# A change to a kernel

A Trainium2 kernel in raw Bass. Each change is traced through the code before it is run; then its result is given, and at the end why.

## The inputs

From the reference program:

~~~python
kernel_name = 'mk_hybrid_d1_jaxref_r8_d0d799'
~~~

The reference program's inputs, by name, type and shape:

~~~text
L0_attn_a_x: float32 [4, 512, 256]
L0_attn_a_Wq_sem: float32 [128, 256]
L0_attn_a_Wk_sem: float32 [128, 256]
L0_attn_a_Wq_geo: float32 [128, 256]
L0_attn_a_Wk_geo: float32 [128, 256]
L0_attn_a_Wv: float32 [256, 256]
L0_attn_a_Wo: float32 [256, 256]
L0_attn_b_Wqg: float32 [256, 3072]
L0_attn_b_Wkv: float32 [256, 3072]
L0_attn_b_Wo: float32 [2048, 256]
L0_attn_b_ls_iaw: float32 [16]
L0_attn_b_ls_hws: float32 [16]
L0_ffn_w1: float32 [704, 256]
L0_ffn_w2: float32 [704, 256]
L0_ffn_w3: float32 [256, 704]
~~~

## The kernel

This version passes the check below. Parts that the changes do not touch are left out, as marked.

~~~python
from contextlib import ExitStack
import concourse.bass as bass
from concourse import mybir
F32 = mybir.dt.float32
F32R = mybir.dt.float32r
BF16 = mybir.dt.bfloat16
F16 = mybir.dt.float16
ALU = mybir.AluOpType
ACT = mybir.ActivationFunctionType
AX = mybir.AxisListType
P = 128
B, S, DM = 4, 512, 256
TOK = B * S
NT = TOK // P
TB = S // P
KD = DM // P
H = 16
DH = 16
NG = B * H // 4
# ... lines 20 to 29 left out
def at(start, n):
    return slice(start, start + n) if isinstance(start, int) else bass.ds(start, n)
def known(v):
    return isinstance(v, int)
# ... lines 34 to 39 left out
def ffn_batches(first, u, batch, loop):
    batch(first, 0, u, ln=u + 1)
    if first:
        with loop(1, B - 1) as b:
            batch(first + b, b, u + b, ln=u + b + 1)
        batch(first + B - 1, B - 1, u + B - 1)
# ... lines 46 to 49 left out
def program(nc, x, consts, wqk, wv, wo_a, w12, w3, wb, wo_b, ls, out, stop=9):
# ... lines 51 to 54 left out
    with ctx:
# ... lines 56 to 60 left out
        xT_hi = sb("xT_hi", [P, KD, TOK], F32R)
        xT_lo = sb("xT_lo", [P, KD, TOK], F32R)
# ... lines 63 to 70 left out
        ident, mask32, sel, ones = (cst[:, i, :] for i in range(4))
# ... lines 72 to 79 left out
        xn = sb("xn", [P, TB, DM])
        ident_h = sb("ident_h", [P, P], F16)
        ls_sb = sb("ls_sb", [P, 2, H])
        head = sb("head", [P, 4, H])
# ... lines 84 to 118 left out
        wob = sb("wob", [P, H, DM])
        wb_raw = sb("wb_raw", [P, KD, HW])
        wob_hi = sb("wob_hi", [P, H, DM], F32R)
        wob_lo = sb("wob_lo", [P, H, DM], F32R)
        bias = sb("bias", [P, TB])
        sq = sb("sq", [P, TB, 2 * DV])
        ss = sb("ss", [P, 3 * TB])
        rs = sb("rs", [P, 3 * TB])
        sa2 = sb("sa2", [P, TB])
        ra = sb("ra", [P, TB])
        qk = sb("qk", [P, TB, 2, DK])
        qk16 = sb("qk16", [P, TB, 6, DK], F16)
        kqT = [sb(f"kqT{i}", [P, 2, S], F16) for i in range(2)]
        qlT = [sb(f"qlT{i}", [P, S], F16) for i in range(2)]
        vn = [sb(f"vn{i}", [P, TB, DV]) for i in range(2)]
        relu = sb("relu", [P, 2, S])
        attn = sb("attn", [P, TB, S])
        silu = sb("silu", [P, S])
        gate = [sb(f"gate{i}", [P, S]) for i in range(2)]
        agg2 = sb("agg2", [P, S])
        gated = sb("gated", [P, S])
        gated_hi = sb("gated_hi", [P, S], F32R)
        gated_lo = sb("gated_lo", [P, S], F32R)
        norm = sb("norm", [P, 3, TB])
        fsig = sb("fsig", [P, 2, S])
# ... lines 144 to 149 stand in the diff
            "const_in", "trig_in", "wqk_in", "wv_in", "woa_in", "ffn_in"))
        x_in = [sem(f"x_in{b}") for b in range(B)]
        half_set, bf_const, wa_hi, wa_lo = (sem(n) for n in ("half_set", "bf_const", "wa_hi", "wa_lo"))
        as_done, as_tot, tot_out, thr_set, below_set, wq_set = (sem(n) for n in (
            "as_done", "as_tot", "tot_out", "thr_set", "below_set", "wq_set"))
        ln_stats, ln_mv, ln_eps, ln_rstd, ln_nmr, ln_xn, ln_tp, ln_hi, ln_lo = (sem(n) for n in (
            "ln_stats", "ln_mv", "ln_eps", "ln_rstd", "ln_nmr", "ln_xn", "ln_tp", "ln_hi", "ln_lo"))
        pj_mm, pj_sem, pj_t, pj_rot, pj_p1, pj_r1, pj_p2, pj_p3, v_mm, v_out = (sem(n) for n in (
            "pj_mm", "pj_sem", "pj_t", "pj_rot", "pj_p1", "pj_r1", "pj_p2", "pj_p3", "v_mm", "v_out"))
        pj_out = [sem(f"pj_out{i}") for i in range(2)]
        ks_ones, vg_pad, vg_set, stack_in = (sem(n) for n in ("ks_ones", "vg_pad", "vg_set", "stack_in"))
        p1_mm, p1_red, m_split, m_tr, m_copied, m_out, m_in = (sem(n) for n in (
            "p1_mm", "p1_red", "m_split", "m_tr", "m_copied", "m_out", "m_in"))
        p2_mm, p2_exp, pv_mm, ot_copied, den_mm, den_out, den_in, den_inv, inv_out, inv_in, inv_mm, rwide_set, ao_set, oa_mm, x_a = (sem(n) for n in (
            "p2_mm", "p2_exp", "pv_mm", "ot_copied", "den_mm", "den_out", "den_in", "den_inv", "inv_out", "inv_in", "inv_mm", "rwide_set", "ao_set", "oa_mm", "x_a"))
        y_out = sem("y_out")
        m3_zero = sem("m3_zero")
        up_mm, sig_set, hid_set, hi_set, lo_set, dn_mm, x_f = (sem(n) for n in (
            "up_mm", "sig_set", "hid_set", "hi_set", "lo_set", "dn_mm", "x_f"))
        wob_in, wob_high, wob_low, wb_in, ls_in, ra_set, ls_exp, r_set, wb_hi, wb_lo = (sem(n) for n in (
            "wob_in", "wob_high", "wob_low", "wb_in", "ls_in", "ra_set", "ls_exp", "r_set", "wb_hi", "wb_lo"))
# ... lines 171 to 174 left out
        sim_mm, relu_set, attn_set, av_mm, agg2_set, gated_set, ghi_set, glo_set, ssum_mm, ssum_out = (sem(n) for n in (
            "sim_mm", "relu_set", "attn_set", "av_mm", "agg2_set", "gated_set", "ghi_set", "glo_set", "ssum_mm", "ssum_out"))
        red_set0, bias_set = sem("kq_red_set"), sem("bias_set")
        norm_set, tanh_set, factor_set, ob_mm, x_b = (sem(n) for n in (
            "norm_set", "tanh_set", "factor_set", "ob_mm", "x_b"))
# ... lines 180 to 184 left out
        LN_BANKS = [5, 6]
# ... lines 186 to 189 left out
        def _(sp):
# ... lines 191 to 217 left out
            def load_stack(k):
# ... lines 219 to 224 left out
                for s, dst, which in ((0, qs, (0, 0, 1, 0, 2, 1)), (1, ks, (0, 1, 0, 2, 0, 1))):
                    for slot, a in enumerate(which):
                        src = scratch[s, a].rearrange("(r h) t -> r h t", h=H)
                        sp.dma_start(dst[slot * DH:(slot + 1) * DH, at(slot_at, 1), :, :].rearrange("p r g t -> p (r g) t"),
                                     src[:, at(head_at, 4), at(token_at, S)]).then_inc(stack_in, 16)
            def move_max(k):
# ... lines 231 to 233 left out
                for a in range(MROWS):
                    if a == 1 and (not known(k) or k >= 1):
                        sp.wait_ge(m_in, read)
                    sp.dma_start(mscratch[at(half_at, 1), a, :].rearrange("o (r c) -> (o r) c", c=P),
                                 mT[a * 16:(a + 1) * 16, :]).then_inc(m_out, 16)
                sp.wait_ge(m_out, written)
                sp.dma_start(qs[KROWS:KROWS + MROWS, at(slot_at, 1), :, :].rearrange("p r g t -> p (r g t)"),
                             mscratch[at(half_at, 1), :, :].rearrange("o a n -> (o a) n")).then_inc(m_in, 16)
# ... lines 242 to 253 left out
            with sp.Fori(1, NG - 3) as k:
# ... lines 255 to 261 left out
            def load_head(h):
                if not known(h) or h:
                    sp.wait_ge(wb_lo, h)
                sp.dma_start(wb_raw[:, :, :], wb[:, at(h, 1), :].rearrange("(k p) o c -> p k (o c)", p=P)).then_inc(wb_in, 16)
            if stop >= 3:
                load_head(0)
                with sp.Fori(1, H) as h:
# ... lines 269 to 273 left out
            elif stop == 3:
                sp.wait_ge(x_b, 2 * B * H)
# ... lines 276 to 284 left out
        def _(pool):
# ... lines 286 to 292 left out
            def ln_rstd_of(u):
                pool.wait_ge(ln_mv, TB * (u + 1))
                pool.tensor_tensor(lnw[:, 0, :], mv[:, :, 1], eps[:, :], ALU.add).then_inc(ln_eps, 1)
                pool.wait_ge(ln_eps, u + 1)
                pool.tensor_tensor(lnw[:, 1, :], lnw[:, 0, :], neghalf[:, 0:TB], ALU.pow).then_inc(ln_rstd, 1)
            pool.wait_ge(half_set, 2)
            for u in range(B):
                ln_rstd_of(u)
# ... lines 301 to 313 left out
            def fill_vg(k, i):
                if not known(k) or k >= 2:
                    pool.wait_ge(pv_mm, k - 1)
                pool.tensor_copy(vg[i][:, :, :, 0:DH],
                                 v_all[:, at(k, 1), :, :].rearrange("p o j (g d) -> p (o j) g d", g=4)).then_inc(vg_set, 1)
            fill_vg(0, 0)
            fill_vg(1, 1)
            with pool.Fori(1, NG // 2) as j:
                fill_vg(2 * j, 0)
                fill_vg(2 * j + 1, 1)
            def low_weights(h):
                two = at(h, 2)
                pool.wait_ge(wob_high, 4)
                pool.tensor_tensor(wob_lo[:, two, :], wob[:, two, :], wob_hi[:, two, :].bitcast(F32), ALU.subtract).then_inc(wob_low, 1)
            ln_rstd_of(B)
            with pool.Fori(B + 1, 3 * B) as u:
                ln_rstd_of(u)
                low_weights(2 * (u - B - 1))
            low_weights(H - 2)
            if stop >= 3:
                def inverse_norms(v):
                    pool.wait_ge(ss_set, v + 1)
                    if not known(v) or v >= 1:
                        pool.wait_ge(vn_set, v)
                    pool.tensor_tensor(rs[:, :], ss[:, :], neghalf[:, 0:3 * TB], ALU.pow).then_inc(rs_set, 1)
                def inverse_aggregate(v):
                    pool.wait_ge(ssum_out, v + 1)
                    if not known(v) or v >= 1:
                        pool.wait_ge(factor_set, v)
                    pool.tensor_tensor(ra[:, :], sa2[:, :], neghalf[:, 0:TB], ALU.pow).then_inc(ra_set, 1)
                def gated_low(v):
                    pool.wait_ge(ghi_set, v + 1)
                    if not known(v) or v >= 1:
                        pool.wait_ge(ob_mm, 2 * v)
                    pool.tensor_tensor(gated_lo[:, :], gated[:, :], gated_hi[:, :].bitcast(F32), ALU.subtract).then_inc(glo_set, 1)
                inverse_norms(0)
                inverse_norms(1)
                gated_low(0)
                inverse_aggregate(0)
                inverse_norms(2)
                with pool.Fori(2, B * H - 1) as u:
                    gated_low(u - 1)
# ... lines 356 to 365 stand in the diff
            act.preload_act_table(ACT.Exp)
            act.wait_ge(const_in, 16)
            act.activation(ident_b[:, :], ident, ACT.Copy).then_inc(bf_const, 1)
            act.activation(mask_b[:, :], mask32, ACT.Copy).then_inc(bf_const, 1)
            act.activation(ident_h[:, :], ident, ACT.Copy).then_inc(bf_const, 1)
            act.wait_ge(wqk_in, 16)
            act.activation(big_hi[:, :], wqk_raw, ACT.Copy).then_inc(wa_hi, 1)
            act.wait_ge(wv_in, 16)
            act.activation(wv_hi[:, :, :].rearrange("p k c -> p (k c)"), wv_raw, ACT.Copy).then_inc(wa_hi, 1)
# ... lines 375 to 381 stand in the diff
            for b in range(B - 1):
                ln_high(b, b)
            act.wait_ge(ffn_in, 3 * 16)
            sum_weights(0)
            sum_weights(1)
            ln_high(B - 1, B - 1)
            sum_weights(2)
            def parts_act(b):
                for s in range(2):
                    n = 2 * b + s
                    act.wait_ge(pj_mm, 3 * n + 1)
                    if not known(b) or b >= 1:
                        act.wait_ge(pj_p3, n - 1)
                    act.activation(rot[:, s, 0], bank[2 + 3 * s][:, :], ACT.Copy).then_inc(pj_sem, 1)
                    act.wait_ge(pj_rot, n + 1)
                    act.wait_ge(pj_sem, n + 1)
                    if not known(b) or b >= 1:
                        act.wait_ge(pj_out[s], b * 3 * 16)
                    act.activation(parts[:, s, 0], rot[:, s], ACT.Copy).then_inc(pj_p1, 1)
                    act.wait_ge(pj_r1, n + 1)
                    act.activation(parts[:, s, 1], rot[:, s], ACT.Copy).then_inc(pj_p2, 1)
            parts_act(0)
            act.wait_ge(as_tot, 1)
            act.activation(total[:, :], bank[1][:, 0:3], ACT.Copy).then_inc(tot_out, 1)
            with act.Fori(1, B) as b:
                parts_act(b)
            def values_out(tiles):
                for t in tiles:
                    act.wait_ge(v_mm, t + 1)
                    act.activation(v_all[:, t // TB * 4:t // TB * 4 + 4, t % TB, :],
                                   bank[V_BANKS[t % 2]][:, 0:DM].rearrange("p (g c) -> p g c", g=4), ACT.Copy).then_inc(v_out, 1)
            def ot_out(k, i):
# ... lines 414 to 416 left out
                act.activation(OTs[:, i], bank[5][:, :], ACT.Copy).then_inc(ot_copied, 1)
# ... lines 418 to 425 left out
            def max_out(k):
# ... lines 427 to 429 left out
                act.activation(mT[:, :], bank[7].bitcast(BF16)[0:MROWS * 16, 0:P], ACT.Copy).then_inc(m_copied, 1)
# ... lines 431 to 444 left out
            def act_group(k, i, between=None):
# ... lines 446 to 449 left out
                if between:
                    between()
# ... lines 452 to 463 left out
            with act.Fori(2, NG // 2 - 1) as j:
# ... lines 465 to 472 left out
            def ffn_high(f, n):
                act.wait_ge(hid_set, n + 1)
                if not known(n) or n >= 3:
                    act.wait_ge(dn_mm, n - 2)
                act.activation(big_hi[:, (f % 3) * S:(f % 3 + 1) * S], hid[:, f % 2], ACT.Copy).then_inc(hi_set, 1)
            def ffn_act(v, b, own, ln=None, last=None):
                for f in range(NF):
                    n = NF * v + f
                    act.wait_ge(up_mm, 2 * n + 1)
                    if not known(n) or n >= 2:
                        act.wait_ge(hid_set, n - 1)
                    act.activation(fsig[:, f % 2], bank[f % 2][:, :], ACT.Sigmoid).then_inc(sig_set, 1)
                    if f or not known(b) or b:
                        ffn_high((f - 1) % NF, n - 1)
                    if known(v) and v == 0 and f >= 2:
                        four = slice(4 * (f - 2), 4 * (f - 1))
                        act.wait_ge(wob_in, 16)
                        act.activation(wob_hi[:, four, :], wob[:, four, :], ACT.Copy).then_inc(wob_high, 1)
                    if ln is not None and f == 3:
                        ln_high(ln, b + 1)
                    if last is not None and f == 5:
                        ln_high(last, b - 1)
# ... lines 495 to 507 stand in the diff
                    act.wait_ge(sim_mm, n + 1)
                    if not known(n) or n >= 2:
                        act.wait_ge(attn_set, n - 1)
                    act.activation(relu[:, j % 2], bank[3 + j % 2], ACT.Relu, bias=bias[:, b:b + 1]).then_inc(relu_set, 1)
                if prv:
                    act.wait_ge(av_mm, u)
                    if not known(u) or u >= 2:
                        act.wait_ge(ssum_mm, u - 1)
                    act.activation(agg2[:, :], bank[5], ACT.Square).then_inc(agg2_set, 1)
                    act.wait_ge(gated_set, u)
                    if not known(u) or u >= 2:
                        act.wait_ge(ob_mm, 2 * (u - 1))
                    act.activation(gated_hi[:, :], gated[:, :], ACT.Copy).then_inc(ghi_set, 1)
                if nxt:
                    act.wait_ge(kqv_mm, u + 2)
                    if not known(u) or u >= 0:
                        act.wait_ge(red_set, u + 1)
                    act.activation(sq[:, :, :].rearrange("p t c -> p (t c)"), psum[:, 0:1024], ACT.Square).then_inc(sq_set, 1)
                if cur:
                    act.wait_ge(tr_mm, u + 1)
                    if not known(u) or u >= 2:
                        act.wait_ge(sim_mm, 4 * (u - 1))
                    act.activation(kqT[p][:, :, :].rearrange("p a t -> p (a t)"), bank[7].bitcast(F16), ACT.Copy).then_inc(tr_out, 1)
                    act.wait_ge(trl_mm, u + 1)
                    act.activation(qlT[p][:, :], bank[4].bitcast(F16)[:, 0:S], ACT.Copy).then_inc(trl_out, 1)
                if prv:
                    act.wait_ge(norm_set, u)
                    act.activation(norm[:, 1, :], norm[:, 0, :], ACT.Tanh).then_inc(tanh_set, 1)
                if nxt:
                    act.wait_ge(gate_mm, u + 2)
                    act.activation(silu[:, :], bank[2], ACT.Silu).then_inc(silu_set, 1)
                if cur:
# ... lines 540 to 542 left out
                if nxt:
# ... lines 544 to 547 left out
                if split:
                    head_high(h + 1)
                if cur:
                    scores_relu(2)
                    scores_relu(3)
                if between:
                    between()
                if nxt:
                    act.wait_ge(qk_set, u + 2)
                    if not known(u) or u >= 0:
                        act.wait_ge(trl_mm, u + 1)
                    act.activation(qk16[:, :, 0:4:2, :], qk[:, :, :, :], ACT.Copy).then_inc(q_hi, 1)
            def head_high(h):
                act.wait_ge(wb_in, 16 * (h + 1))
                if not known(h) or h >= 1:
                    act.wait_ge(gate_mm, B * h)
                act.activation(big_hi[:, 0:KD * HW], wb_raw[:, :, :].rearrange("p k c -> p (k c)"),
                               ACT.Copy).then_inc(wb_hi, 1)
            if stop >= 3:
                act.wait_ge(r_set, 3)
                act.wait_ge(dn_mm, NF * B)
                head_high(0)
                act.preload_act_table(ACT.Silu)
                att_act(-1, 3, True, False, False, False, between=lambda: ln_high(3 * B - 1, B - 1))
                for b in range(B):
                    att_act(0, b, True, True, b > 0, b == 2)
                with act.Fori(1, H - 1) as h:
# ... lines 575 to 584 stand in the diff
            dve.memset(m3[:, :], 0.0).then_inc(m3_zero, 1)
            def ln_stat(u, b):
                for t in range(TB):
                    dve.bn_stats(stats[:, t, :], xres[:, at(b * TB + t, 1), :].rearrange("p o c -> p (o c)")).then_inc(ln_stats, 1)
                dve.wait_ge(ln_stats, TB * (u + 1))
                if not known(u):
                    dve.memset(hold[:, :], 0.0)
                for t in range(TB):
                    dve.bn_aggr(mv[:, t, :], stats[:, t, :]).then_inc(ln_mv, 1)
            def ln_norm(u, b):
                dve.wait_ge(ln_rstd, u + 1)
                dve.scalar_tensor_tensor(lnw[:, 2, :], mv[:, :, 0], -1.0, lnw[:, 1, :], ALU.mult, ALU.mult).then_inc(ln_nmr, 1)
                dve.wait_ge(ln_nmr, u + 1)
                if not known(u) or u >= 1:
                    dve.wait_ge(ln_tp, 2 * u)
                for t in range(TB):
                    dve.tensor_scalar(xn[:, t, :], xres[:, at(b * TB + t, 1), :].rearrange("p o c -> p (o c)"),
                                      lnw[:, 1, t:t + 1], lnw[:, 2, t:t + 1], ALU.mult, ALU.add).then_inc(ln_xn, 1)
# ... lines 603 to 609 stand in the diff
                dve.tensor_tensor(big_lo[:, :], wqk_raw, big_hi[:, :].bitcast(F32), ALU.subtract).then_inc(wa_lo, 1)
                dve.wait_ge(wa_hi, 2)
                dve.tensor_tensor(wv_lo[:, :, :].rearrange("p k c -> p (k c)"), wv_raw,
                                  wv_hi[:, :, :].rearrange("p k c -> p (k c)").bitcast(F32), ALU.subtract).then_inc(wa_lo, 1)
            dve.wait_ge(x_in[0], 16)
            ln_stat(0, 0)
            for b in range(B):
                ln_norm(b, b)
                if b < B - 1:
                    dve.wait_ge(x_in[b + 1], 16)
                    ln_stat(b + 1, b + 1)
                if b == 0:
                    weights_low()
                ln_low(b, b)
            dve.wait_ge(trig_in, 16)
            def third_part(n, s):
                dve.wait_ge(pj_p2, n + 1)
                dve.tensor_tensor(parts[:, s, 2], rot[:, s], parts[:, s, 1], ALU.subtract).then_inc(pj_p3, 1)
            def rope_and_parts(b):
                for s in range(2):
                    n = 2 * b + s
# ... lines 631 to 647 left out
            with dve.Fori(2, B) as b:
# ... lines 649 to 688 left out
            def add_out(k, r):
# ... lines 690 to 692 left out
                rows = xres[:, at((k // 4) * TB + 2 * r, 2), :]
# ... lines 694 to 719 left out
            with dve.Fori(2, NG // 2 - 1) as j:
                dve_group(2 * j, 0)
                dve_group(2 * j + 1, 1)
            dve_group(NG - 2, NG % 2)
            ln_stat(B, 0)
            dve_group(NG - 1, (NG - 1) % 2)
            ln_norm(B, 0)
            invert_wide(NG - 2)
            dve_group(NG, NG % 2)
            normalise(NG - 2, NG % 2)
            invert_wide(NG - 1)
            ln_low(B, 0)
            add_out(NG - 2, 0)
            add_out(NG - 2, 1)
            normalise(NG - 1, (NG - 1) % 2)
            def ffn_low(f, n):
                dve.wait_ge(hi_set, n + 1)
                dve.tensor_tensor(big_lo[:, (f % 3) * S:(f % 3 + 1) * S], hid[:, f % 2],
                                  big_hi[:, (f % 3) * S:(f % 3 + 1) * S].bitcast(F32), ALU.subtract).then_inc(lo_set, 1)
            def ffn_add(v, b):
                dve.wait_ge(dn_mm, NF * (v + 1))
                for r in range(2):
# ... lines 742 to 747 stand in the diff
                    n = NF * v + f
                    dve.wait_ge(sig_set, n + 1)
                    dve.wait_ge(up_mm, 2 * n + 2)
                    if not known(n) or n >= 2:
                        dve.wait_ge(lo_set, n - 1)
# ... lines 753 to 758 stand in the diff
                        add_out(NG - 1, 0)
                        add_out(NG - 1, 1)
                        dve.wait_ge(x_a, 2 * NG)
                    if ln is not None and f == 2:
                        ln_norm(ln, b + 1)
                    if last is not None and f == 2:
                        dve.wait_ge(x_f, 2 * v)
                        dve.memset(hold[:, :], 0.0)
                        ln_stat(last, b - 1)
                    if ln is not None and f == 4:
                        ln_low(ln, b + 1)
                    if last is not None and f == 4:
                        ln_norm(last, b - 1)
                    if last is not None and f == 5:
                        ln_low(last, b - 1)
                if ln is None:
                    ffn_low(NF - 1, n)
                    ffn_add(v, b)
            dve.wait_ge(ls_exp, 2)
            dve.tensor_scalar(head[:, 0, :], head[:, 0, :], 1.0, None, ALU.add).then_inc(r_set, 1)
            dve.wait_ge(r_set, 1)
            dve.reciprocal(head[:, 1, :], head[:, 0, :]).then_inc(r_set, 1)
            dve.wait_ge(r_set, 2)
            dve.tensor_scalar(head[:, 2, :], head[:, 1, :], -1.0, 1.0, ALU.mult, ALU.add).then_inc(r_set, 1)
            dve.wait_ge(x_a, 2 * NG - 2)
            if stop >= 2:
                ffn_batches(0, B, ffn_dve, dve.Fori)
                dve.wait_ge(x_f, 2 * B)
            def head_low(h):
                dve.wait_ge(wb_hi, h + 1)
# ... lines 789 to 795 stand in the diff
                    dve.wait_ge(relu_set, TB * u + j + 1)
                    if j == 0 and past(1):
                        dve.wait_ge(av_mm, u)
                    dve.tensor_tensor(attn[:, j], relu[:, j % 2], relu[:, j % 2], ALU.mult).then_inc(attn_set, 1)
                def add_head(r):
                    dve.wait_ge(ob_mm, 2 * (u - 1) + r + 1)
                    for t in range(2):
                        row = xres[:, ((b - 1) % B) * TB + 2 * r + t, :]
                        last = dve.scalar_tensor_tensor(row, bank[6][:, t * DM:(t + 1) * DM], norm[:, 2, 2 * r + t:2 * r + t + 1],
                                                        row, ALU.mult, ALU.add)
# ... lines 806 to 812 stand in the diff
                        dve.wait_ge(glo_set, u - 1)
                    dve.tensor_tensor(gated[:, :], bank[5], gate[1 - p][:, :], ALU.mult).then_inc(gated_set, 1)
                if cur:
                    dve.wait_ge(q_hi, u + 1)
# ... lines 817 to 823 stand in the diff
                    dve.wait_ge(sq_set, u + 2)
                    if past(0):
                        dve.wait_ge(rs_set, u + 1)
                    dve.tensor_reduce(ss[:, 0:8].rearrange("p (t a) -> p t a", t=TB),
                                      sq[:, :, 0:2 * DK].rearrange("p t (a d) -> p t a d", a=2), AX.X, ALU.add).then_inc(red_set0, 1)
# ... lines 829 to 835 stand in the diff
                    dve.wait_ge(tanh_set, u)
                    dve.scalar_tensor_tensor(norm[:, 2, :], norm[:, 1, :], head[:, 3, at(hp, 1)], ra[:, :],
                                             ALU.mult, ALU.mult).then_inc(factor_set, 1)
                    dve.wait_ge(factor_set, u)
                    add_head(0)
                if cur:
                    square(0)
                    square(1)
                if between:
                    between()
                if nxt:
                    hn = h + (b + 1) // 4
                    dve.wait_ge(rs_set, u + 2)
                    inv_q = rs[:, 0:8].rearrange("p (t a) -> p t a", t=TB)[:, :, 1]
                    dve.tensor_scalar(inv_q, inv_q, head[:, 1, at(hn, 1)], None, ALU.mult).then_inc(rq_set, 1)
                    dve.wait_ge(rq_set, u + 2)
                    dve.tensor_tensor(qk[:, :, :, :], proj[:, :, 0:2 * DK].rearrange("p t (a d) -> p t a d", a=2),
                                      rs[:, 0:8].rearrange("p (t a o) -> p t a o", t=TB, o=1).broadcast_to([P, TB, 2, DK]),
                                      ALU.mult).then_inc(qk_set, 1)
                if cur:
                    square(2)
                if nxt:
                    dve.tensor_tensor(vn[1 - p][:, :, :], proj[:, :, 2 * DK:],
                                      rs[:, 8:12].rearrange("p (t o) -> p t o", o=1).broadcast_to([P, TB, DV]),
                                      ALU.mult).then_inc(vn_set, 1)
                if cur:
# ... lines 862 to 868 stand in the diff
                ln_stat(3 * B - 1, B - 1)
                ln_norm(3 * B - 1, B - 1)
                att_dve(-1, 3, True, False, False, False, between=lambda: ln_low(3 * B - 1, B - 1))
                for b in range(B):
                    att_dve(0, b, True, True, b > 0, b == 2)
# ... lines 874 to 886 stand in the diff
        def _(pe):
            def ln_transpose(u):
                for k in range(KD):
                    pe.wait_ge(ln_xn, TB * (u + 1))
# ... lines 891 to 897 stand in the diff
                if not known(b) or b >= 1:
                    pe.wait_ge(pj_rot, n - 1)
                    pe.wait_ge(pj_sem, n - 1)
                for m in range(3):
                    c = (3 * s + m) * P
                    for i, (w, xt) in enumerate(((big_hi, xT_hi), (big_hi, xT_lo), (big_lo, xT_hi))):
                        for k in range(KD):
                            last = pe.matmul(bank[2 + 3 * s + m][:, :], w[:, k * 768 + c:k * 768 + c + P],
                                             xt[:, k, at(b * S, S)], start=(i == 0 and k == 0), stop=(i == 2 and k == KD - 1))
                    last.then_inc(pj_mm, 1)
            pe.wait_ge(const_in, 16)
            for u in range(B - 1):
                ln_transpose(u)
            pe.wait_ge(wa_lo, 1)
            project_qk(0, 0)
            ln_transpose(B - 1)
            pe.wait_ge(ln_lo, B * KD)
            project_qk(0, 1)
            pe.wait_ge(as_done, 3)
            pe.matmul(bank[1][:, 0:3], ones, asum[:, :], start=True, stop=True).then_inc(as_tot, 1)
            with pe.Fori(1, B) as b:
                project_qk(b, 0)
                project_qk(b, 1)
            def project_v(t):
                if t >= 2:
                    pe.wait_ge(v_out, t - 1)
                for i, (xt, w) in enumerate(((xT_hi, wv_hi), (xT_hi, wv_lo), (xT_lo, wv_hi))):
# ... lines 925 to 933 left out
            def scores1(k, g):
                if g == 0:
                    pe.wait_ge(stack_in, (k + 1) * 12 * 16)
                r = at(k % 4, 1)
# ... lines 938 to 950 left out
            def scores2(k, g):
                if g == 0:
                    pe.wait_ge(m_in, (k + 1) * 16)
                r = at(k % 4, 1)
# ... lines 955 to 1005 left out
            def project_out(k, r):
# ... lines 1007 to 1009 left out
                for t in range(2):
                    last = pe.matmul(bank[OUT_BANKS[at_end(k)][r]][:, t * DM:(t + 1) * DM], values_of(k)[:, (2 * r + t) * P:(2 * r + t + 1) * P],
                                     woa[:, at(k % 4, 1), :].rearrange("p o c -> p (o c)"), start=True, stop=True)
# ... lines 1013 to 1039 left out
            with pe.Fori(2, NG // 2 - 1) as j:
# ... lines 1041 to 1047 left out
            ln_transpose(B)
            for r in range(2):
                project_out(NG - 2, r)
            def ffn_up(f, n, b):
                if not known(n) or n >= 2:
                    pe.wait_ge(hid_set, n - 1)
                for w in range(2):
                    for i, xt in enumerate((xT_hi, xT_lo)):
                        for k in range(KD):
                            last = pe.matmul(bank[2 * w + f % 2][:, :], w12q[:, w, k, f * P:(f + 1) * P], xt[:, k, at(b * S, S)],
                                             start=(i == 0 and k == 0), stop=(i == 1 and k == KD - 1))
                    last.then_inc(up_mm, 1)
            def ffn_down(f, n, v):
                pe.wait_ge(lo_set, n + 1)
                if f == 0 and known(v) and v == 0:
                    pe.wait_ge(x_a, 2 * NG)
                elif f == 0:
                    pe.wait_ge(x_f, 2 * v)
                for t in range(TB):
                    for i, part in enumerate((big_hi, big_lo)):
                        last = pe.matmul(bank[DOWN_BANKS[t // 2]][:, (t % 2) * DM:(t % 2 + 1) * DM],
                                         part[:, (f % 3) * S + t * P:(f % 3) * S + (t + 1) * P], w3q[:, f, :],
                                         start=(f == 0 and t % 2 == 0 and i == 0), stop=(f == NF - 1 and i == 1), skip_group_check=True)
                last.then_inc(dn_mm, 1)
            def ffn_pe(v, b, own, ln=None, last=None):
# ... lines 1073 to 1082 stand in the diff
                        ffn_down(f - 2 + NF, n - 2, v - 1)
                    if ln is not None and f == 3:
                        ln_transpose(ln)
                    if last is not None and f == 5:
                        ln_transpose(last)
                if ln is None:
                    for f in range(NF - 2, NF):
                        ffn_down(f, NF * v + f, v)
            if stop >= 2:
# ... lines 1092 to 1098 stand in the diff
                def project_kqv():
                    if bn == 0:
                        pe.wait_ge(wb_lo, h + 2)
                    if past(0):
                        pe.wait_ge(vn_set, u + 1)
                    for t in range(TB):
                        tok = slice(bn * S + t * P, bn * S + (t + 1) * P)
                        for i, (xt, w) in enumerate(((xT_hi, big_hi), (xT_hi, big_lo), (xT_lo, big_hi))):
                            for k in range(KD):
                                last = pe.matmul(psum[:, t * 2 * DV:(t + 1) * 2 * DV], xt[:, k, tok], w[:, k * HW:k * HW + 2 * DV],
                                                 start=(i == 0 and k == 0), stop=(i == 2 and k == KD - 1))
                    last.then_inc(kqv_mm, 1)
                def project_gate():
                    if past(0):
                        pe.wait_ge(silu_set, u + 1)
                    for i, (w, xt) in enumerate(((big_hi, xT_hi), (big_lo, xT_hi), (big_hi, xT_lo))):
                        for k in range(KD):
                            last = pe.matmul(bank[2], w[:, k * HW + 2 * DV:(k + 1) * HW], xt[:, k, bn * S:(bn + 1) * S],
                                             start=(i == 0 and k == 0), stop=(i == 2 and k == KD - 1))
                    last.then_inc(gate_mm, 1)
                def transpose_kq():
# ... lines 1120 to 1133 left out
                def similarities(j):
                    n = TB * u + j
                    if j == 0:
                        pe.wait_ge(tr_out, u + 1)
                        pe.wait_ge(trl_out, u + 1)
                        if past(1):
                            pe.wait_ge(ssum_out, u)
# ... lines 1141 to 1149 left out
                        if past(1):
                            pe.wait_ge(gated_set, u)
                    last = pe.matmul(bank[5], vn[p][:, j, :], attn[:, j], start=(j == 0), stop=(j == TB - 1))
                    if j == TB - 1:
                        last.then_inc(av_mm, 1)
                def sum_squares():
                    pe.wait_ge(agg2_set, u)
                    pe.wait_ge(relu_set, TB * u - 1)
                    for t in range(TB):
                        last = pe.matmul(bank[3][:, t:t + 1], agg2[:, t * P:(t + 1) * P], ones[:, 0:1], start=True, stop=True)
                    last.then_inc(ssum_mm, 1)
                def project(r):
                    hp = h - (1 if b == 0 else 0)
                    pe.wait_ge(glo_set, u)
                    if r == 1 or past(2):
                        pe.wait_ge(x_b, 2 * (u - 1) + r)
                    for t in range(2):
                        for i, (g, w) in enumerate(((gated_hi, wob_hi), (gated_hi, wob_lo), (gated_lo, wob_hi))):
                            last = pe.matmul(bank[6][:, t * DM:(t + 1) * DM], g[:, (2 * r + t) * P:(2 * r + t + 1) * P],
                                             w[:, at(hp, 1), :].rearrange("p o c -> p (o c)"), start=(i == 0), stop=(i == 2))
# ... lines 1170 to 1180 stand in the diff
                if between:
                    between()
# ... lines 1183 to 1189 stand in the diff
                    aggregate(0)
                    similarities(3)
                    aggregate(1)
                    aggregate(2)
                    aggregate(3)
            if stop >= 3:
                pe.wait_ge(ln_lo, 2 * (3 * B - 1))
                pe.wait_ge(bf_const, 3)
                att_pe(-1, 3, True, False, False, between=lambda: ln_transpose(3 * B - 1))
                pe.wait_ge(wob_low, H // 2)
                for b in range(B):
                    att_pe(0, b, True, True, b > 0)
                with pe.Fori(1, H - 1) as h:
# ... lines 1203 to 1212 stand in the diff
    a = {k: np.asarray(v) for k, v in inputs.items()}
    half = DH // 2
    dim_major = np.array([h * half + d for d in range(half) for h in range(H)])
    swapped = np.array([h * half + (d + half // 2) % half for d in range(half) for h in range(H)])
    wqk = np.concatenate([a["L0_attn_a_Wq_sem"].T[:, dim_major], a["L0_attn_a_Wq_geo"].T[:, dim_major],
                          a["L0_attn_a_Wq_geo"].T[:, swapped], a["L0_attn_a_Wk_sem"].T[:, dim_major],
                          a["L0_attn_a_Wk_geo"].T[:, dim_major], a["L0_attn_a_Wk_geo"].T[:, swapped]], axis=1)
    wo = a["L0_attn_a_Wo"].T.reshape(4, 4, DH, DM)
    wo_a = np.zeros((4, 4, 2 * DH, DM), np.float32)
    wo_a[:, :, :DH] = wo
    wo_a = wo_a.reshape(4, P, DM).transpose(1, 0, 2)
    qg = a["L0_attn_b_Wqg"].reshape(DM, H, DK + DV)
    kv = a["L0_attn_b_Wkv"].reshape(DM, H, DK + DV)
    wb = np.concatenate([kv[:, :, :DK], qg[:, :, :DK], kv[:, :, DK:], qg[:, :, DK:]], axis=2)
    ls = np.broadcast_to(np.stack([a["L0_attn_b_ls_iaw"], a["L0_attn_b_ls_hws"]])[None], (P, 2, H))
    d = np.arange(P) // H
    inv_freq = (np.float32(1.0) / np.float32(10000.0) ** (np.arange(0, half, 2, dtype=np.float32) / np.float32(half))).astype(np.float32)
    angle = (np.arange(S, dtype=np.float32)[None, :] * inv_freq[d % (half // 2)][:, None]).astype(np.float32)
    sign = np.where(d < half // 2, -1.0, 1.0)[:, None]
    i = np.arange(P)
# ... lines 1233 to 1255 left out
~~~

## The check

Each version is built for the chip and then run in the instruction-level simulator with its race detector on. The run must end, and the outputs must be finite and agree with the reference within bounds. A version can fail by a data race, a semaphore race, a deadlock, NaN or inf, wrong values, a read of memory that it has not written, or a refusal by the build. The simulator fills memory that was never written with NaN and refuses most reads of bytes that still belong to an earlier tile. The race detector takes semaphore waits and drains, with what follows from them, as order. Queue order serves between TensorE's matmuls and transposes, except in the row-tile case below; on another engine it does not order a compute instruction's write after an earlier compute instruction's read, whatever the distance. It also counts as data races, when nothing orders them, two engines on one PSUM bank and 32-partition quadrant, reads included; two matmuls from different row tiles of one tiling mode into one bank and quadrant; and two Pool instructions in which different Q7 cores both read or both write the same 16 partitions, the cores being counted from each operand's start partition. A wait on an engine's compute instruction covers its earlier compute instructions. Most reads of SBUF or PSUM bytes last written under another tensor's name are refused, padding included.

## Change 1, to the kernel above

~~~diff
--- before.py
+++ after.py
@@ -144,6 +144,8 @@
         hid = sb("hid", [P, 2, S])
         psum = ctx.enter_context(nc.psum_tensor("psum", [P, 8 * 512], F32))
         bank = [psum[:, i * 512:(i + 1) * 512] for i in range(8)]
+        def ln_banks(u):
+            return (0, 1) if known(u) and u == 3 * B else LN_BANKS
         def values_of(k):
             return ao_last if known(k) and k == NG - 1 else aoT[:, :]
         const_in, trig_in, wqk_in, wv_in, woa_in, ffn_in = (sem(n) for n in (
@@ -356,10 +358,12 @@
                     inverse_aggregate(u - 1)
                     inverse_norms(u + 1)
                 for v in range(B * H - 2, B * H):
+                    if v == B * H - 2:
+                        ln_rstd_of(3 * B)
                     gated_low(v)
                     inverse_aggregate(v)
             if stop >= 4:
-                with pool.Fori(3 * B, 4 * B) as u:
+                with pool.Fori(3 * B + 1, 4 * B) as u:
                     ln_rstd_of(u)
         @block.scalar
         def _(act):
@@ -375,7 +379,7 @@
             def ln_high(u, b):
                 for k in range(KD):
                     act.wait_ge(ln_tp, 2 * u + k + 1)
-                    act.activation(xT_hi[:, k, at(b * S, S)], bank[LN_BANKS[k]], ACT.Copy).then_inc(ln_hi, 1)
+                    act.activation(xT_hi[:, k, at(b * S, S)], bank[ln_banks(u)[k]], ACT.Copy).then_inc(ln_hi, 1)
             def sum_weights(w):
                 act.activation(junk[w], raw[w], ACT.Abs, accum_out=asum[:, w:w + 1]).then_inc(as_done, 1)
                 act.wait_ge(as_done, w + 1)
@@ -495,13 +499,15 @@
                 if ln is None:
                     ffn_high(NF - 1, n)
             def ffn_act_all(first, u):
+                if first:
+                    att_act(H, 0, False, False, True)
                 act.preload_act_table(ACT.Sigmoid)
                 if first == 0:
                     ln_high(u, 0)
                 ffn_batches(first, u, ffn_act, act.Fori)
             if stop >= 2:
                 ffn_act_all(0, B)
-            def att_act(h, b, nxt, cur, prv, split, between=None):
+            def att_act(h, b, nxt, cur, prv, split=False, between=None):
                 u, p = B * h + b, b % 2
                 def scores_relu(j):
                     n = TB * u + j
@@ -575,10 +581,8 @@
                     for b in range(B):
                         att_act(h, b, True, True, True, b == 2)
                 for b in range(B):
-                    att_act(H - 1, b, b < 3, True, True, False)
-                att_act(H, 0, False, False, True, False)
+                    att_act(H - 1, b, b < 3, True, True, between=(lambda: ln_high(3 * B, 0)) if b == 3 else None)
             if stop >= 4:
-                ln_high(3 * B, 0)
                 ffn_act_all(B, 3 * B)
         @block.vector
         def _(dve):
@@ -603,7 +607,7 @@
             def ln_low(u, b):
                 for k in range(KD):
                     dve.wait_ge(ln_hi, 2 * u + k + 1)
-                    dve.tensor_tensor(xT_lo[:, k, at(b * S, S)], bank[LN_BANKS[k]],
+                    dve.tensor_tensor(xT_lo[:, k, at(b * S, S)], bank[ln_banks(u)[k]],
                                       xT_hi[:, k, at(b * S, S)].bitcast(F32), ALU.subtract).then_inc(ln_lo, 1)
             def weights_low():
                 dve.wait_ge(wa_hi, 1)
@@ -742,6 +746,8 @@
                     rows = xres[:, at(b * TB + 2 * r, 2), :]
                     dve.tensor_tensor(rows, bank[DOWN_BANKS[r]].rearrange("p (t c) -> p t c", t=2), rows, ALU.add).then_inc(x_f, 1)
             def ffn_dve(v, b, own, ln=None, last=None):
+                if known(v) and v == B:
+                    att_dve(H, 0, False, False, True, halves=(0,))
                 if ln is not None:
                     ln_stat(ln, b + 1)
                 for f in range(NF):
@@ -753,6 +759,9 @@
                     dve.tensor_tensor(hid[:, f % 2], bank[2 + f % 2][:, :], fsig[:, f % 2], ALU.mult).then_inc(hid_set, 1)
                     if f or not known(b) or b:
                         ffn_low((f - 1) % NF, n - 1)
+                    if known(v) and v == B and f == 1:
+                        att_dve(H, 0, False, False, True, halves=(1,))
+                        dve.wait_ge(x_b, 2 * B * H)
                     if f == 1 and (not known(b) or b):
                         ffn_add(v - 1, b - 1)
                     if f == 1 and known(v) and v == 0:
@@ -789,7 +798,7 @@
                 dve.tensor_tensor(big_lo[:, 0:KD * HW], wb_raw[:, :, :].rearrange("p k c -> p (k c)"),
                                   big_hi[:, 0:KD * HW].bitcast(F32), ALU.subtract).then_inc(wb_lo, 1)
             proj = psum[:, 0:1024].rearrange("p (t c) -> p t c", t=TB)
-            def att_dve(h, b, nxt, cur, prv, split, between=None):
+            def att_dve(h, b, nxt, cur, prv, split=False, between=None, halves=(0, 1)):
                 u, p = B * h + b, b % 2
                 past = lambda n: not known(u) or u >= n
                 def square(j):
@@ -806,7 +815,7 @@
                     last.then_inc(x_b, 1)
                 if cur:
                     dve.tensor_copy(bias[:, b:b + 1], head[:, 2, at(h, 1)]).then_inc(bias_set, 1)
-                if prv:
+                if prv and 0 in halves:
                     dve.wait_ge(agg2_set, u)
                     dve.wait_ge(gate_set, u)
                     if past(2):
@@ -817,7 +826,7 @@
                     dve.tensor_tensor(qk16[:, :, 1:5:3, :], qk[:, :, :, :], qk16[:, :, 0:4:2, :], ALU.subtract).then_inc(q_lo, 1)
                     dve.wait_ge(q_lo, u + 1)
                     dve.tensor_copy(qk16[:, :, 3:6:2, :], qk16[:, :, 2:5:2, :]).then_inc(q_dup, 1)
-                if prv:
+                if prv and 0 in halves:
                     dve.wait_ge(ssum_mm, u)
                     dve.tensor_scalar(sa2[:, :], bank[3][:, 0:TB], NORM_EPS ** 2, None, ALU.max).then_inc(ssum_out, 1)
                 if nxt:
@@ -829,7 +838,7 @@
                     dve.tensor_reduce(ss[:, 8:12], sq[:, :, 2 * DK:], AX.X, ALU.add).then_inc(red_set, 1)
                     dve.wait_ge(red_set, u + 2)
                     dve.tensor_scalar(ss[:, :], ss[:, :], NORM_EPS ** 2, None, ALU.max).then_inc(ss_set, 1)
-                if prv:
+                if prv and 0 in halves:
                     hp = h - (1 if b == 0 else 0)
                     dve.wait_ge(ra_set, u)
                     dve.tensor_tensor(norm[:, 0, :], sa2[:, :], ra[:, :], ALU.mult).then_inc(norm_set, 1)
@@ -862,7 +871,7 @@
                     square(3)
                 if split:
                     head_low(h + 1)
-                if prv:
+                if prv and 1 in halves:
                     add_head(1)
             if stop >= 3:
                 head_low(0)
@@ -874,13 +883,16 @@
                 with dve.Fori(1, H - 1) as h:
                     for b in range(B):
                         att_dve(h, b, True, True, True, b == 2)
-                for b in range(B):
-                    att_dve(H - 1, b, b < 3, True, True, False)
-                att_dve(H, 0, False, False, True, False)
+                att_dve(H - 1, 0, True, True, True)
+                att_dve(H - 1, 1, True, True, True)
+                def first_stat():
+                    dve.wait_ge(x_b, 2 * (B * (H - 1) + 1))
+                    ln_stat(3 * B, 0)
+                att_dve(H - 1, 2, True, True, True, between=first_stat if stop >= 4 else None)
+                if stop >= 4:
+                    ln_norm(3 * B, 0)
+                att_dve(H - 1, 3, False, True, True)
             if stop >= 4:
-                dve.wait_ge(x_b, 2 * B * H)
-                ln_stat(3 * B, 0)
-                ln_norm(3 * B, 0)
                 ln_low(3 * B, 0)
                 ffn_batches(B, 3 * B, ffn_dve, dve.Fori)
         @block.tensor
@@ -891,7 +903,7 @@
                     if not known(u) or u >= 1:
                         pe.wait_ge(ln_lo, 2 * u - 1 + k)
                     for t in range(TB):
-                        last = pe.transpose(bank[LN_BANKS[k]][:, t * P:(t + 1) * P], xn[:, t, k * P:(k + 1) * P], ident)
+                        last = pe.transpose(bank[ln_banks(u)[k]][:, t * P:(t + 1) * P], xn[:, t, k * P:(k + 1) * P], ident)
                     last.then_inc(ln_tp, 1)
             def project_qk(b, s):
                 n = 2 * b + s
@@ -1073,10 +1085,14 @@
                 pe.wait_ge(ln_lo, 2 * (own + 1))
                 for f in range(NF):
                     n = NF * v + f
+                    if known(v) and v == B and f == 1:
+                        pe.wait_ge(ssum_out, B * H)
                     ffn_up(f, n, b)
                     if known(v) and v == 0 and f == 1:
                         project_out(NG - 1, 0)
                         project_out(NG - 1, 1)
+                    if known(v) and v == B and f < 2:
+                        att_pe(H, 0, False, False, True, halves=(f,))
                     if f >= 2:
                         ffn_down(f - 2, n - 2, v)
                     elif not known(b) or b:
@@ -1092,7 +1108,7 @@
                 pe.wait_ge(rwide_set, 2)
                 pe.wait_ge(ao_set, NG - 2)
                 ffn_batches(0, B, ffn_pe, pe.Fori)
-            def att_pe(h, b, nxt, cur, prv, between=None):
+            def att_pe(h, b, nxt, cur, prv, between=None, halves=(0, 1)):
                 u, p = B * h + b, b % 2
                 bn = (b + 1) % B
                 past = lambda n: not known(u) or u >= n
@@ -1170,11 +1186,11 @@
                     last.then_inc(ob_mm, 1)
                 if nxt:
                     project_kqv()
-                if prv:
+                if prv and 0 in halves:
                     sum_squares()
                 if cur:
                     transpose_kq()
-                if prv:
+                if prv and 0 in halves:
                     project(0)
                 if nxt:
                     project_gate()
@@ -1183,7 +1199,7 @@
                 if cur:
                     similarities(0)
                     similarities(1)
-                if prv:
+                if prv and 1 in halves:
                     project(1)
                 if cur:
                     similarities(2)
@@ -1203,10 +1219,8 @@
                     for b in range(B):
                         att_pe(h, b, True, True, True)
                 for b in range(B):
-                    att_pe(H - 1, b, b < 3, True, True)
-                att_pe(H, 0, False, False, True)
+                    att_pe(H - 1, b, b < 3, True, True, between=(lambda: ln_transpose(3 * B)) if b == 3 and stop >= 4 else None)
             if stop >= 4:
-                ln_transpose(3 * B)
                 ffn_batches(B, 3 * B, ffn_pe, pe.Fori)
 def laid_out(inputs):
     import numpy as np
~~~

### Trace

**Step 1, the hunks.** In order:
- `ln_banks(u)` gives banks (0, 1) for known u = 3B = 12, otherwise `LN_BANKS` (5, 6).
- Pool: `ln_rstd_of(12)` moves before `gated_low(62)`; the later loop starts at 13.
- ACT: `ln_high` takes `ln_banks`. `att_act(H, 0)` moves into `ffn_act_all`, before the Sigmoid preload. `ln_high(12, 0)` becomes `between` of `att_act(H-1, 3)`.
- DVE: `ln_low` takes `ln_banks`. `att_dve(H, 0)` splits into halves: 0 at the head of `ffn_dve(v=4)`, 1 at its f = 1 with a wait x_b >= 128. `ln_stat(12, 0)` goes inside `att_dve(H-1, 2)`, `ln_norm(12, 0)` after it.
- PE: `ln_transpose(12)` becomes `between` of `att_pe(H-1, 3)`. `att_pe(H, 0)` splits over f = 0 and f = 1 of v = 4, with a wait ssum_out >= 64 before `ffn_up(1)`.

B = 4 and H = 16, so u = 60..63 for head 15, and u = 64 is the tail unit.

**Step 2, is xres batch 0 final at `first_stat`?** `att_dve(u)` adds unit u-1, two x_b increments each. Batch 0 of head 15 is unit 60, added at u = 61, after which x_b = 122. `first_stat` waits `2 * (B * (H - 1) + 1)` = 122. The reads follow the writes under a named wait.

**Step 3, the statistics chain.** Pool reaches `ln_rstd_of(12)` after its dynamic loop ends with u = 62: `gated_low(61)`, `inverse_aggregate(61)`, `inverse_norms(63)`. The last needs ss_set >= 64, which `att_dve(62)` raises before `between`. Pool then needs ln_mv >= 52, from `first_stat`. DVE next waits rs_set >= 64, already given by `inverse_norms(63)`, and afterwards `ln_norm` waits ln_rstd >= 13. Could Pool block DVE at `gated_low(62)`? It stands behind `ln_rstd_of(12)`, so ln_rstd arrives first. The rows of `lnw` and `mv` that are overwritten were last read in `ln_norm(11)`; its reads precede the bn_aggr whose ln_mv increments Pool awaits. `stats` was last read by the bn_aggr of 11, whose ln_mv fed the ln_rstd >= 12 that DVE already awaited.

**Step 4, banks 0 and 1 under the transpose.** `proj` is `psum[:, 0:1024]`, exactly these banks. Its last filling is `project_kqv` at u = 62; at u = 63 `b < 3` is false, so there is none. Readers are ACT's Square and DVE's qk and vn products in `att_dve(62)`. `ln_transpose(12)` waits ln_xn >= 52, raised by `ln_norm(12)` after `att_dve(62)`; that body waited sq_set >= 64 itself. All readers are therefore finished. `project(0)` uses bank 6 and the similarities use 3 and 4, so no other printed access meets banks 0 and 1 there.

**Step 5, xT batch 0.** `ln_high(12, 0)` overwrites xT_hi[:, :, 0:512]. The last attention reader is `att_pe(H-2, 3)` with bn = 0. ln_tp >= 25 comes from PE after those matmuls, closing the hazard; `ln_low` inherits it through ln_hi.

**Step 6, reuse of banks 0 to 3 by `ffn_up`.** `ffn_pe(4)` first waits ln_lo >= 26, so ACT and DVE have both read banks 0 and 1. f = 0 writes banks 0 and 2. Bank 2's Silu belongs to `att_act(62)`, earlier on ACT than the tr_out = 64 increment that DVE and PE work on unit 63 rests on; `pe.wait_ge(tr_out, u + 1)` covers it. Bank 3 is used by `sum_squares`, after `relu_set >= 255`, which covers similarity j = 2 of unit 63. DVE reads it into sa2 and raises ssum_out to 64. f = 1 writes banks 1 and 3: could it overtake that read? `pe.wait_ge(ssum_out, B * H)` stands before `ffn_up(1)`, so no.

**Step 7, cycle test over the tail.**
- ACT: `att_act(64)` waits av_mm >= 64 (from `att_pe(63)`), raises agg2_set, waits gated_set 64, raises ghi_set, then waits norm_set 64.
- DVE: after `ln_low(12)` (ln_hi from ACT's earlier `between`), half 0 makes gated, then waits ssum_mm >= 64.
- PE: ln_lo 26, `ffn_up(0)` (hid_set >= n-1 already met by the first FFN), `sum_squares` (agg2_set), then `project(0)` with glo_set >= 64 and x_b >= 126; `add_head(1)` of u = 63 gave 126.
- Pool: `gated_low(63)` on ghi_set 64, then `inverse_aggregate(63)` on ssum_out 64, giving ra_set.
- DVE: norm_set, tanh from ACT, factor, `add_head(0)` on ob_mm >= 127, x_b = 127.
- PE: ssum_out, `ffn_up(1)`, `project(1)` on x_b >= 127.
- ACT then does Sigmoid f = 0 and 1 and `ffn_high(0)`. DVE does hid 0, hid 1, `ffn_low(0)`, then `add_head(1)` on ob_mm >= 128.

PE issues `project(1)` before any f = 2 work, so nothing waits backwards.

**Step 8, banks 5 and 6 for `ln_transpose(13)`.** It no longer follows LN use of those banks by its ln_lo wait alone. Bank 5 was read by Square and gated; PE's glo_set >= 64 follows both. Bank 6 is read by `add_head(1)` at f = 1. `ln_transpose(13)` at f = 3 needs ln_xn >= 56, from `ln_norm(13)` at f = 2, behind `dve.wait_ge(x_b, 2 * B * H)`. The bank is free.

**Step 9, the removed wait x_b >= 128 before the LN.** `ln_stat(13, 1)` reads batch 1, added at u = 62. The DVE has since waited on its own q_lo 64 and factor_set 64, which cover earlier DVE work. Batch 2, added at u = 63, is covered by factor_set 64; batch 3 by the new wait of 128 at f = 1, two batches before its statistics.

**Step 10, weights and buffers.** `ffn_high(0)` overwrites big_hi[:, 0:512], where head 15's weights lay; their last use is `att_pe(62)`, behind hid_set. `gated_hi` and `wob_hi` are separate tensors. `ffn_down(0)` waits x_f >= 8, already met. DOWN_BANKS stands in left-out lines; banks 4 and 7, if taken, had their unit-63 readers completed through attn_set and tr_out.

**Step 11, names and calls.** `att_act`, `att_dve` and `att_pe` are referenced only when v = 4 or first = 4, after their definitions. In the dynamic loops v is unknown, so the hooks stay silent, and u unknown selects `LN_BANKS`, as u = 13..15 needs. The Tanh of u = 64 runs before the Sigmoid preload.

**Step 12, weighing.** No fault found. The riskiest new accesses are `ffn_up(1)` on bank 3, closed by the ssum_out wait, and the transpose into banks 0 and 1, closed by ln_xn. The forecast is a pass, with small doubt from left-out lines.

Verdict before the run: it passes the check (chance of passing: 88 in 100).

### Result

The version passed the check.

## Why change 1 passed

A near version failed with a data race:

~~~text
PsumBankConflict: PSUM bank conflict (core 0): PE WRITE(psum) and the earlier DVE READ(psum) both use PSUM bank 3, partitions 0-31, and nothing orders them: the earlier instruction is DVE instruction #2045 and engine PE is only synchronized with DVE instructions through #2044.
Prior Instruction I-3823 : DVE TensorScalarPtr wait:S[ssum_mm]>=64 out=[dt.float32@sa2_set:[[4, 128], [1, 4]]] in=[dt.float32@psum_set+1536:[[4096, 128], [1, 4]], 0.000000000000000000000001] op0=AluOpType.max reverse0=False op1=AluOpType.bypass reverse1=False apply_transpose=False is_tensor_scalar_addr=False is_scalar_tensor_tensor=False is_tensor_tensor_scan=False negate_second_output=False  update:S[ssum_out]++1
[cut]
~~~

From that version to this one:

~~~diff
--- before.py
+++ after.py
@@ -1086,4 +1086,6 @@
                 for f in range(NF):
                     n = NF * v + f
+                    if known(v) and v == B and f == 1:
+                        pe.wait_ge(ssum_out, B * H)
                     ffn_up(f, n, b)
                     if known(v) and v == 0 and f == 1:
~~~

The weakest place is PSUM bank 3 when the tail unit u = 64 is interleaved with `ffn_pe` at v = 4. `sum_squares` writes four columns of `bank[3]`, DVE reads them into `sa2` and raises ssum_out to 64, and `ffn_up` at f = 1 writes `bank[2 * w + f % 2]`, that is banks 1 and 3.

In the kernel before the change, `ln_low(3 * B, 0)` followed `att_dve(H, 0)` on DVE, so `pe.wait_ge(ln_lo, 2 * (own + 1))` covered that read. Now `ln_low` comes first, so the same wait, ln_lo >= 26, says nothing about it. The `glo_set` wait in `project(0)` reaches back only to the `gated` product.

The near version lacks `pe.wait_ge(ssum_out, B * H)`. Its message names a PE write and DVE instruction #2045, the `max` with `out=[dt.float32@sa2_set` that waits `S[ssum_mm]>=64`, with PE synchronized only through #2044, likely the `gated` product. The PE instruction is not named; it is likely the w = 1 matmul of `ffn_up(1)`.

The deciding rule is in the message and in the Trainium skill's PSUM page: a TensorE write and a VectorE read of one bank and quadrant must be ordered. The added wait for 64 orders them. A chip was not run.

The trace in hindsight. The forecast was right. Step 6 decided it: it asked whether `ffn_up(1)` could overtake the `sa2` read of bank 3 and closed that with the ssum_out wait, the very line the near version lacks. Step 7 showed that the wait makes no cycle.

Step 11 has one false phrase, "u unknown selects `LN_BANKS`, as u = 13..15 needs": u = 13 reaches the LN helpers as a known integer through `ln=u + 1`; it gets `LN_BANKS` because 13 differs from 12. Only 14 and 15 come from the dynamic loop. Step 3 says too much of `ln_norm(11)`: `lnw[:, 0, :]` and `mv[:, :, 1]` were last read on Pool, in `ln_rstd_of(11)`, and the ln_rstd >= 12 wait in `ln_norm(11)` covers those reads.

Step 10 guessed banks 4 and 7 for DOWN_BANKS, whose line is left out. Step 4 rested partly on the left-out body of `similarities`. The pass settles these doubts in the simulator only.

To carry over. When LayerNorm work is moved ahead of a tail that it used to follow, list which reads its completion semaphore no longer covers, and check that the first matmul or transpose writing each of those PSUM banks stands behind a wait that follows the read, for instance one on the reader's own semaphore.
